# A change to a kernel

A Trainium2 kernel in raw Bass. Each change is traced through the code before it is run; then its result is given, and at the end why.

## The inputs

From the reference program:

~~~python
kernel_name = 'mk_flamingo_gated_d1_seqx_r8_4ef6cb'
~~~

The reference program's inputs, by name, type and shape:

~~~text
x: float32 [32, 128, 128]
ctx_1024: float32 [32, 120, 128]
mask_Bx1x1xS2_ik0: int32 [32, 1, 1, 120]
g_xattn: float32 [1]
g_ffn: float32 [1]
L0_xattn_Wq: float32 [128, 128]
L0_xattn_bq: float32 [128]
L0_xattn_Wk: float32 [128, 128]
L0_xattn_bk: float32 [128]
L0_xattn_Wv: float32 [128, 128]
L0_xattn_bv: float32 [128]
L0_ffn_w_up: float32 [512, 128]
L0_ffn_w_down: float32 [128, 512]
~~~

## The kernel

This version passes the check below. Parts that the changes do not touch are left out, as marked.

~~~python
from contextlib import ExitStack
import concourse.bass as bass
from concourse import mybir
F32 = mybir.dt.float32
F32R = mybir.dt.float32r
BF16 = mybir.dt.bfloat16
I32 = mybir.dt.int32
ALU = mybir.AluOpType
ACT = mybir.ActivationFunctionType
AX = mybir.AxisListType
B, S, D = 32, 128, 128
KV = 120
H, HD = 16, 8
F = 512
NB = 4
QUADS = B // NB
R = 4
PAIRS = 2
J = 4
FC = F // 128
FS = 3
LN_EPS = 1e-5
RMS_EPS = 1e-8
SCALE = float(HD) ** -0.5
VC = 32
MASKED_SCORE = -1e30
MASKED_EXP = -1e38
def flamingo_kernel(nc, x, context, mask, g_xattn, g_ffn, wq, bq, wk, bk, wv, bv, w_up, w_down, out):
    ctx = ExitStack()
    with ctx:
# ... lines 31 to 34 left out
        def sem(name):
            return ctx.enter_context(nc.semaphore(name))
        xs = sb("xs", [S, B + 1, D])
        ident = sb("ident", [128, 128])
        ident_b = sb("ident_b", [128, 128], BF16)
        ident_d = sb("ident_d", [128, 128])
        ones = sb("ones", [128, 128])
# ... lines 42 to 59 left out
        stats = sb("stats", [S, NB, 6])
        moments = sb("moments", [S, NB, 2])
        var_eps = sb("var_eps", [S, NB])
        rstd = sb("rstd", [S, NB])
        xn = sb("xn", [S, NB, D])
        xn_t = sb("xn_t", [D, NB * S])
        context_t = sb("context_t", [D, NB, KV])
        q_all = sb("q_all", [128, NB * S])
        k_all = [sb(f"k_all{p}", [128, NB * KV]) for p in range(2)]
        q_pairs = [sb(f"q_pairs{p}", [128, PAIRS, NB * S], F32R) for p in range(2)]
        q_diag = [sb(f"q_diag{p}", [128, R, NB * S]) for p in range(2)]
        k_rows = [sb(f"k_rows{p}", [128, PAIRS * R * NB * KV], F32R) for p in range(2)]
        k_pairs = [k.rearrange("p (u n c) -> p u n c", u=PAIRS, n=R) for k in (k_rows[0][:], k_rows[1][:])]
        v_blocks = [sb(f"v_blocks{p}", [KV, NB, H, VC]) for p in range(2)]
        neg_max = [sb(f"neg_max{p}", [S, R, 32], BF16) for p in range(2)]
# ... lines 75 to 78 left out
        att_t = sb("att_t", [128, 2, S])
# ... lines 80 to 115 left out
        ps_k = psum("ps_k", [128, R * 512])
        ps_q = psum("ps_q", [128, PAIRS * 512])
        ps_o = psum("ps_o", [128, 512])
        ps_p = psum("ps_p", [128, 512])
        k_bank = [ps_k[:, r * 512:(r + 1) * 512] for r in range(R)]
        down_bank = ps_q[:, 0:512]
# ... lines 122 to 127 stand in the diff
        ld_gates = sem("ld_gates")
        ld_qk_bias = sem("ld_qk_bias")
        ld_v_bias = sem("ld_v_bias")
# ... lines 131 to 136 left out
        ones_ok = sem("ones_ok")
        power_ok = sem("power_ok")
        vzero_ok = sem("vzero_ok")
        vones_ok = sem("vones_ok")
        pad_ok = [sem(f"pad_ok{p}") for p in range(2)]
        tanh_ok = sem("tanh_ok")
        gbias_ok = sem("gbias_ok")
# ... lines 144 to 149 left out
        expb_ok = sem("expb_ok")
# ... lines 151 to 153 left out
        stats_ok = sem("stats_ok")
        moments_ok = sem("moments_ok")
        vareps_ok = sem("vareps_ok")
        rstd_ok = sem("rstd_ok")
        xn_ok = sem("xn_ok")
        xb_ok = sem("xb_ok")
        xt_ps = sem("xt_ps")
        xt_ok = sem("xt_ok")
# ... lines 162 to 164 left out
        q_ok = sem("q_ok")
        k_ps = sem("k_ps")
        k_ok = sem("k_ok")
        v_ps = sem("v_ps")
# ... lines 169 to 174 stand in the diff
        rowsum_ok = sem("rowsum_ok")
        rowof_ok = sem("rowof_ok")
        maxt_ps = sem("maxt_ps")
        maxrows_ok = sem("maxrows_ok")
        st_ps = sem("st_ps")
        exp_ok = sem("exp_ok")
        o_ps = sem("o_ps")
        o_ok = sem("o_ok")
        t_ps = sem("t_ps")
        den_ok = sem("den_ok")
# ... lines 185 to 214 left out
        rms_ok = sem("rms_ok")
        rmse_ok = sem("rmse_ok")
        pairs_ok = sem("pairs_ok")
# ... lines 218 to 229 stand in the diff
        block = ctx.enter_context(nc.Block())
        def quads(eng, step):
            with eng.Fori(0, QUADS // 2 - 1) as it:
                for par in range(2):
                    step(it, par, 2)
            step(QUADS // 2 - 1, 0, 1)
            step(QUADS // 2 - 1, 1, 0)
# ... lines 237 to 260 stand in the diff
            sp.dma_start(mask_all[:], mask.rearrange("(q n) k -> q (n k)", n=NB)).then_inc(ld_mask_all, 16)
            sp.dma_start(mask_rows[:], mask).then_inc(ld_masks, 16)
# ... lines 263 to 270 stand in the diff
                for n in range(R):
                    sp.dma_start(k_pairs[par][2 * n::2 * R, u, n, :].bitcast(F32),
                                 k_all[par][64 * u + n:64 * u + 64:R, :]).then_inc((first_ok, rest_ok)[u][par], 16)
            def spread_mask(q, par):
                sp.dma_start(k_pairs[par][1::64].bitcast(F32).rearrange("p u n c -> p (u n) c"),
                             masked_rows[:, bass.ds(q, 1), :].to_broadcast([2, PAIRS * R, NB * KV])) \
                    .then_inc(first_ok[par], 16)
            sp.wait_ge(masked_ok, 1)
            for n in range(2):
                sp.dma_start(masked_rows[n:n + 1], masked[:]).then_inc(maskrow_ok, 16)
            sp.wait_ge(pad_ok[0], 3)
            sp.wait_ge(maskrow_ok, 32)
# ... lines 283 to 310 stand in the diff
                sp.dma_start(out[bass.ds(q * NB, NB)].rearrange("b s d -> s b d"),
                             xs[:, bass.ds(q * NB + 1, NB), :]).then_inc(st_out, 16)
            for b in (B - NB, B - NB // 2):
                sp.wait_ge(res_ok, RES0 + b + NB // 2)
                sp.dma_start(out[b:b + NB // 2].rearrange("b s d -> s b d"), xs[:, b + 1:b + 1 + NB // 2, :]) \
                    .then_inc(st_out, 16)
            sp.wait_ge(st_out, 16 * (QUADS + 1))
        @block.gpsimd
        def _(pool):
            pool.memset(ident[:], 0.0).then_inc(ident_zero, 1)
            pool.wait_ge(ident_zero, 1)
            pool.affine_select(out=ident[:], in_=ident[:], compare_op=ALU.not_equal, fill=1.0, base=0,
                               pattern=[[-1, 128]], channel_multiplier=1).then_inc(ident_ok, 1)
            pool.memset(k_rows[0][:].bitcast(F32), 0.0).then_inc(pad_ok[0], 1)
# ... lines 325 to 327 left out
            def deviations(q):
                pool.wait_ge(vareps_ok, q + 1)
                pool.tensor_tensor(rstd[:], var_eps[:], minus_half[:, 0:NB], ALU.pow).then_inc(rstd_ok, 1)
            def add_bias(q):
                pool.wait_ge(xn_ok, NB * (q + 1))
                pool.tensor_tensor(xs[:, bass.ds(q * NB + 1, NB), :], xs[:, bass.ds(q * NB + 1, NB), :],
                                   gated_bias[:].rearrange("p (o n) -> p o n", o=1).to_broadcast([S, NB, D]),
                                   ALU.add).then_inc(xb_ok, 1)
            def exp_biases(q, par):
                pool.tensor_copy(exp_bias_quad[par][:], exp_bias[:, bass.ds(q * NB, NB)]).then_inc(bquad_ok, 1)
            def value_ones(par):
                pool.memset(bass.AP(v_blocks[par], 16, [[NB * H * VC, KV], [2 * VC, NB * H // 2], [VC + 1, 2]]), 1.0) \
                    .then_inc(vones_ok, 1)
            pool.wait_ge(power_ok, 3)
            deviations(0)
            pool.memset(ones[:], 1.0).then_inc(ones_ok, 1)
            deviations(1)
            pool.wait_ge(vzero_ok, 1)
            value_ones(0)
            pool.wait_ge(expb_ok, 1)
            exp_biases(0, 0)
# ... lines 349 to 361 stand in the diff
                pool.tensor_tensor(root[:, cols], var2[:, cols], half[:, cols], ALU.pow).then_inc(root_ok, 1)
                pool.wait_ge(moments2_ok, 5 * n + 5)
                pool.tensor_tensor(root_eps[:, cols], var2_eps[:, cols], half[:, cols], ALU.pow) \
                    .then_inc(root_ok, 1)
            def step(k, par, ahead):
                q = 2 * k + par
                if ahead:
                    pool.wait_ge(exp_ok, PAIRS * NB * q + EXP0)
# ... lines 370 to 379 stand in the diff
                    pool.tensor_tensor(h_lo[par][:, c, :], act_h[par][:, c, :], h_hi[par][:, c, :].bitcast(F32),
                                       ALU.subtract).then_inc(hlo_ok, 1)
            low_parts(0, 0)
            roots(2)
            low_parts(1, 1)
            def stage(k, par, ahead):
# ... lines 386 to 389 left out
                pool.tensor_tensor(rms_eps[:], rms[:], eps[:], ALU.add).then_inc(rmse_ok, 1)
                if ahead >= 2:
                    low_parts(q + 2, par)
            quads_deep(pool, stage)
        @block.scalar
        def _(act):
# ... lines 396 to 400 left out
            act.activation(ident_b[:], ident[:], ACT.Copy).then_inc(ident_b_ok, 1)
# ... lines 402 to 414 left out
            def evacuate(task, q, par, bank):
                if task == XT:
                    act.wait_ge(xt_ps, q + 1)
                    act.activation(xn_t[:], bank, ACT.Copy).then_inc(xt_ok, 1)
                elif task == CT:
                    act.wait_ge(ct_ps, q + 1)
                    act.activation(context_t[:].rearrange("p b k -> p (b k)"), bank[:, 0:NB * KV], ACT.Copy) \
                        .then_inc(ct_ok, 1)
                elif task == QP:
                    act.wait_ge(q_ps, q + 1)
                    act.activation(q_all[:], bank, ACT.Identity, bias=qk_bias[:, 0:1]).then_inc(q_ok, 1)
                elif task == KP:
                    act.wait_ge(k_ps, q + 1)
                    act.activation(k_all[par][:], bank[:, 0:NB * KV], ACT.Identity, bias=qk_bias[:, 1:2]) \
                        .then_inc(k_ok, 1)
                else:
                    act.wait_ge(vzero_ok, 1 + par)
                    act.wait_ge(v_ps, q + 1)
                    act.activation(bass.AP(v_blocks[par], 0, [[NB * H * VC, KV], [2 * VC, NB * H // 2],
                                                              [VC + HD, 2], [1, HD]]),
                                   bank[0:KV].rearrange("p (m a i) -> p m a i", a=2, i=HD), ACT.Copy) \
                        .then_inc(v_ok, 1)
            act.wait_ge(bias_ok, 1)
            for task, q, bank in first_tasks:
                evacuate(task, q, q, bank)
# ... lines 440 to 447 stand in the diff
                act.activation(y_hi[:], ps_p[:], ACT.Copy).then_inc(yhi_ok, 1)
# ... lines 449 to 462 stand in the diff
                    t = NB * q + b
# ... lines 464 to 487 stand in the diff
            quads(act, step)
            out_of_bank(B)
            def gelus(q, par):
                for c in range(FC):
                    act.wait_ge(up_ps, FC * q + c + 1)
                    act.activation(act_h[par][:, c, :], k_bank[c], ACT.Gelu).then_inc(gelu_ok, 1)
# ... lines 494 to 513 left out
        def _(pe):
# ... lines 515 to 525 left out
            def prepare(task, q, k, par, bank):
                if task == XT:
                    pe.wait_ge(xn_ok, NB * (q + 1))
                    for b in range(NB):
                        mm = pe.transpose(bank[:, b * S:(b + 1) * S], xn[:, b, :], ident[:])
                    mm.then_inc(xt_ps, 1)
                elif task == CT:
                    pe.wait_ge(ld_ctx[par], 16 * (k + 1))
                    for b in range(NB):
                        mm = pe.transpose(bank[:, b * KV:(b + 1) * KV], context_in[:, par, b, :], ident[0:KV, 0:KV])
                    mm.then_inc(ct_ps, 1)
                elif task == QP:
                    pe.wait_ge(xt_ok, q + 1)
                    pe.matmul(bank, w_t[:, 0, :], xn_t[:], start=True, stop=True).then_inc(q_ps, 1)
                elif task == KP:
                    pe.wait_ge(ct_ok, q + 1)
                    pe.matmul(bank[:, 0:NB * KV], w_t[:, 1, :], context_t[:].rearrange("p b k -> p (b k)"),
                              start=True, stop=True).then_inc(k_ps, 1)
                else:
                    pe.wait_ge(ct_ok, q + 1)
                    for b in range(NB):
                        mm = pe.matmul(bank[0:KV, b * D:(b + 1) * D], context_t[:, b, :], w_t[:, 2, :],
                                       start=True, stop=True)
                    mm.then_inc(v_ps, 1)
            def by_query(b, par, u):
                for s in range(2):
                    rows = slice(64 * s, 64 * s + 64)
                    mm = pe.matmul(ps_q[:, s * 512:s * 512 + R * KV], q_pairs[par][rows, u, b * S:(b + 1) * S],
                                   k_pairs[par][rows, u, :, b * KV:(b + 1) * KV], start=True, stop=True)
                mm.then_inc(s_ps, 1)
            def by_key(b, par):
                for r in range(R):
                    rows = slice(32 * r, 32 * r + 32)
# ... lines 559 to 566 stand in the diff
                        rows = slice(32 * r, 32 * r + R)
                        mm = pe.matmul(k_bank[r][0:KV, n * S:(n + 1) * S], row_of[rows, n, :], max_rows[rows, :],
                                       start=False, stop=(n == R - 1))
                mm.then_inc(st_ps, 1)
            def products(b, par, u):
                for a in range(2):
                    for j in range(J):
                        h = 8 * u + 2 * j + a
                        mm = pe.matmul(ps_o[32 * j:32 * j + 32, u * S:(u + 1) * S], v_blocks[par][:, b, h, :],
                                       probs[b % 2][:, h // R, h % R, :], start=(a == 0), stop=(a == 1))
                return mm
# ... lines 578 to 584 stand in the diff
            for task, q, bank in first_tasks:
                if (task, q) == (CT, 1):
                    pe.wait_ge(v_ok, 1)
                prepare(task, q, 0, q, bank)
# ... lines 589 to 602 stand in the diff
                mm = pe.matmul(ps_o[:, n * S:(n + 1) * S], ones[:], ones[:], start=True, stop=True)
            mm.then_inc(o_ps, O0)
# ... lines 605 to 639 stand in the diff
            def step(k, par, ahead):
                q = 2 * k + par
                for b in range(NB):
# ... lines 643 to 670 stand in the diff
                            pe.wait_ge(tern_ok, n + 1)
                            for c in range(FC):
                                mm = pe.transpose(bank[:, c * 128:(c + 1) * 128], tern[:, n, c * 128:(c + 1) * 128],
# ... lines 674 to 692 stand in the diff
            quads(pe, step)
            def up(q):
                pe.wait_ge(yhi_ok, q + 1)
                pe.wait_ge(ylo_ok, q + 1)
                for c in range(FC):
                    w = wu_t[:, c * 128:(c + 1) * 128]
                    pe.wait_ge(gelu_ok, FC * q + c + 1)
                    pe.matmul(k_bank[c], w, y_hi[:], start=True, stop=False)
                    pe.matmul(k_bank[c], w, y_lo[:], start=False, stop=True).then_inc(up_ps, 1)
            def sum_squares(b, par):
                return pe.matmul(ps_o[:, b:b + 1], square_sum[:, par, b * S:(b + 1) * S],
                                 ones[:, 0:1], start=True, stop=True)
            def down(q, par, last=False):
# ... lines 706 to 711 left out
                if last:
                    for b in range(NB):
                        mm = sum_squares(b, par)
                    mm.then_inc(ssq_ps, 1)
                for c in range(FS):
# ... lines 717 to 719 left out
                    mm = pe.matmul(down_bank, wd_t[:, c, :], h_lo[par][:, c, :], start=False, stop=(c == FS - 1))
                    if c < FS - 1 and not last:
                        sum_squares(c, par)
                mm.then_inc(down_ps, 1)
                if not last:
                    for b in range(FS - 1, NB):
                        mm = sum_squares(b, par)
                    mm.then_inc(ssq_ps, 1)
            def turn_out(q):
                pe.wait_ge(ft_ok, FT0 + q + 1)
                pe.wait_ge(res_ok, RES0 + NB * q)
                for b in range(NB):
                    mm = pe.transpose(back_bank[:, b * D:(b + 1) * D], ffn_t[:, b * S:(b + 1) * S], ident[:])
                mm.then_inc(back_ps, 1)
            up(0)
            turn_back(B)
# ... lines 736 to 742 left out
                    turn_y(q + 2)
                down(q, par, last=(ahead == 0))
                turn_out(q)
# ... lines 746 to 776 stand in the diff
                dve.tensor_tensor(att[:].rearrange("p (m a i) -> p m a i", a=2, i=HD),
                                  turned[:, :, 0:2 * HD].rearrange("p m (a i) -> p m a i", a=2),
                                  inv_den[:].rearrange("p (m a o) -> p m a o", a=2, o=1).to_broadcast([S, H // 2, 2, HD]),
                                  ALU.mult).then_inc(att_ok, 1)
            def residual(t):
                dve.wait_ge(att_ok, t + 1)
                dve.tensor_tensor(xs[:, t, :], xs[:, t, :], att[:], ALU.add).then_inc(x2_ok, 1)
            def measure(t):
                dve.wait_ge(x2_ok, X20 + t + 1)
                dve.bn_stats(stats2[:, t], xs[:, t, :]).then_inc(stats2_ok, 1)
            dve.memset(var2[:], 0.0)
            for n in range(2):
                dve.memset(neg_max[n][:], 0.0).then_inc(maxzero_ok, 1)
# ... lines 790 to 798 stand in the diff
            dve.tensor_copy(mask_rows_f[:], mask_rows[:]).then_inc(maskf_ok, 1)
            dve.wait_ge(rstd_ok, 1)
            for b in range(NB):
                dve.tensor_scalar(xn[:, b, :], xs[:, b + 1, :], moments[:, b, 0:1],
                                  rstd[:, b:b + 1], ALU.subtract, ALU.mult).then_inc(xn_ok, 1)
            dve.wait_ge(maskt_ps, 1)
            dve.tensor_scalar(exp_bias[:], ps_o[0:KV, 0:B], 0.0, MASKED_EXP, ALU.is_equal, ALU.mult).then_inc(expb_ok, 1)
# ... lines 806 to 828 stand in the diff
                dve.wait_ge(ld_ffn, 32)
                for n in range(2):
                    dve.tensor_reduce(abs_sum[:, n:n + 1], raws[n], AX.X, ALU.add, apply_absolute_value=True) \
                        .then_inc(abs_ok, 1)
            def weights_below():
                dve.wait_ge(abs_ps, 1)
                dve.tensor_scalar(thresh[:], ps_p[:, 0:2], 1.0 / (F * D), 0.5, ALU.mult, ALU.mult).then_inc(thresh_ok, 1)
                dve.tensor_scalar(neg_thresh[:], ps_p[:, 0:2], 1.0 / (F * D), -0.5, ALU.mult, ALU.mult) \
# ... lines 837 to 840 left out
            def ternary_weights(n):
                dve.wait_ge(neg_ok, n + 1)
                dve.scalar_tensor_tensor(out=tern[:, n, :], in0=raws[n], scalar=thresh[:, n:n + 1],
                                         in1=tern_neg[:, n, :], op0=ALU.is_gt, op1=ALU.subtract) \
                    .then_inc(tern_ok, 1)
            def moments_of(n):
# ... lines 847 to 849 left out
                dve.tensor_tensor(mean2[:, cols], even[:, :, 1], odd[:, :, 1], ALU.add).then_inc(moments2_ok, 1)
                dve.tensor_tensor(mean_gap[:, cols], even[:, :, 1], odd[:, :, 1], ALU.subtract).then_inc(moments2_ok, 1)
# ... lines 852 to 854 left out
                dve.scalar_tensor_tensor(out=mean_gap[:, cols], in0=mean_gap[:, cols], scalar=0.25,
                                         in1=mean_gap[:, cols], op0=ALU.mult, op1=ALU.mult).then_inc(gap_ok, 1)
                dve.wait_ge(gap_ok, 2 * n + 2)
                dve.scalar_tensor_tensor(out=var2[:, cols], in0=var2[:, cols], scalar=1.0 / D, in1=mean_gap[:, cols],
                                         op0=ALU.mult, op1=ALU.add).then_inc(moments2_ok, 1)
                dve.wait_ge(moments2_ok, 5 * n + 4)
                dve.tensor_scalar(var2_eps[:, cols], var2[:, cols], LN_EPS, None, ALU.add).then_inc(moments2_ok, 1)
            def scales_of(n):
                cols = SEGMENTS[n]
                dve.wait_ge(root_ok, 2 * n + 2)
                dve.scalar_tensor_tensor(out=ffn_den[:, cols], in0=root_eps[:, cols], scalar=RMS_EPS,
                                         in1=root[:, cols], op0=ALU.mult, op1=ALU.add).then_inc(den2_ok, 1)
                dve.wait_ge(den2_ok, n + 1)
                dve.reciprocal(ffn_scale[:, cols], ffn_den[:, cols]).then_inc(scale2_ok, 1)
            def norm(q):
                for b in range(NB):
                    dve.tensor_scalar(y[:, b, :], xs[:, q * NB + b + 1, :],
                                      mean2[:, bass.ds(q * NB + b + 1, 1)], ffn_scale[:, bass.ds(q * NB + b + 1, 1)],
                                      ALU.subtract, ALU.mult).then_inc(y_ok, 1)
            def low_part(q):
                dve.wait_ge(yhi_ok, q + 1)
                dve.tensor_tensor(y_lo[:], ps_p[:], y_hi[:].bitcast(F32), ALU.subtract).then_inc(ylo_ok, 1)
            def step(k, par, ahead):
                q = 2 * k + par
# ... lines 879 to 898 stand in the diff
                        weight_sums()
                    if ahead == 0 and b == 0:
                        weights_below()
                        moments_of(1)
                    if ahead == 0 and b == 1:
                        ternary_weights(0)
                        ternary_weights(1)
                    if ahead == 0 and b == 2:
                        scales_of(0)
                        scales_of(1)
                        dve.wait_ge(scale2_ok, 1)
                        norm(0)
                    if ahead == 0 and b == 3:
                        low_part(0)
                        norm(1)
            quads_deep(dve, step)
# ... lines 915 to 944 left out
            def mean_squares(q):
                dve.wait_ge(ssq_ps, q + 1)
                dve.tensor_scalar(mean_sq[:], ps_o[:, 0:NB], 1.0 / F, None, ALU.mult) \
                    .then_inc(meansq_ok, 1)
            def stage(k, par, ahead):
# ... lines 950 to 956 stand in the diff
                    high_parts(q + 2, par)
                dve.wait_ge(rmse_ok, q + 1)
# ... lines 959 to 964 left out
                dve.wait_ge(back_ps, q + 1)
                for b in range(NB):
# ... lines 967 to 973 stand in the diff
            quads_deep(dve, stage)
_INS = ["x", "ctx_1024", "mask_Bx1x1xS2_ik0", "g_xattn", "g_ffn", "L0_xattn_Wq", "L0_xattn_bq", "L0_xattn_Wk",
# ... lines 976 to 992 left out
~~~

## The check

Each version is built for the chip and then run in the instruction-level simulator with its race detector on. The run must end, and the outputs must be finite and agree with the reference within bounds. A version can fail by a data race, a semaphore race, a deadlock, NaN or inf, wrong values, a read of memory that it has not written, or a refusal by the build. The simulator fills memory that was never written with NaN and refuses most reads of bytes that still belong to an earlier tile.

## Change 1, to the kernel above

~~~diff
--- before.py
+++ after.py
@@ -122,6 +122,7 @@
         back_bank = ps_q[:, 512:1024]
         turned_max = ps_o[:, 2 * S:3 * S]
         ld_x = [sem(f"ld_x{p}") for p in range(2)]
+        ld_x_late = [sem(f"ld_x_late{p}") for p in range(2)]
         ld_w = sem("ld_w")
         ld_masks = sem("ld_masks")
         ld_mask_all = sem("ld_mask_all")
@@ -169,6 +170,7 @@
         v_ok = sem("v_ok")
         first_ok = [sem(f"first_ok{p}") for p in range(2)]
         rest_ok = [sem(f"rest_ok{p}") for p in range(2)]
+        diag_ok = [sem(f"diag_ok{p}") for p in range(2)]
         s_ps = sem("s_ps")
         max_ok = sem("max_ok")
         maxzero_ok = sem("maxzero_ok")
@@ -218,12 +220,13 @@
         rinv_ok = sem("rinv_ok")
         res_ok = sem("res_ok")
         st_out = sem("st_out")
-        EXP0, O0, X20 = 1, 1, 1
+        EXP0, O0, T0, X20 = 1, 1, 1, 1
         GELU0, SUM0, MEANSQ0, FT0, RES0 = FC, 1, 1, 1, 1
         XT, CT, QP, KP, VP = "x", "context", "Q", "K", "V"
-        tasks_at = {0: ((VP, 1),), 1: ((CT, 2),), 2: ((XT, 2), (KP, 2)), 3: ((QP, 2),)}
+        before_products = {0: XT, 1: QP, 2: KP}
+        after_products = {0: CT, 3: VP}
         first_tasks = ((CT, 0, k_bank[0]), (XT, 0, ps_p[:]), (KP, 0, k_bank[1]), (QP, 0, k_bank[3]),
-                       (VP, 0, k_bank[2]), (CT, 1, k_bank[0]), (XT, 1, k_bank[1]))
+                       (VP, 0, k_bank[2]), (CT, 1, k_bank[0]), (XT, 1, k_bank[1]), (KP, 1, ps_p[:]))
         def by_dimension(ap):
             return ap.rearrange("p (r n i) -> p r i n", r=R, n=R)
         SEGMENTS = (slice(0, B + 1 - 2 * NB), slice(B + 1 - 2 * NB, B + 1 - NB), slice(B + 1 - NB, B + 1))
@@ -237,24 +240,25 @@
         def quads_deep(eng, step):
             with eng.Fori(0, QUADS // 2 - 2) as it:
                 for par in range(2):
-                    step(it, par, 3)
+                    step(it, par, 4)
             for last in range(4):
                 step(QUADS // 2 - 2 + last // 2, last % 2, 3 - last)
-        def spread_queries(eng, par):
+        def spread_pairs(eng, par):
             for u in range(PAIRS):
                 eng.dma_start(q_pairs[par][0::2, u, :].bitcast(F32), q_all[64 * u:64 * u + 64, :]) \
                     .then_inc(first_ok[par], 16)
+        def spread_diag(eng, par):
             for n in range(R):
-                eng.dma_start(q_diag[par][n::R, n, :], q_all[n::R, :]).then_inc(rest_ok[par], 16)
+                eng.dma_start(q_diag[par][n::R, n, :], q_all[n::R, :]).then_inc(diag_ok[par], 16)
         @block.sync
         def _(sp):
-            def load_x(q, par):
+            def load_x(q, loaded):
                 sp.dma_start(xs[:, bass.ds(q * NB + 1, NB), :], x[bass.ds(q * NB, NB)].rearrange("b s d -> s b d")) \
-                    .then_inc(ld_x[par], 16)
+                    .then_inc(loaded, 16)
             def load_context(q, par):
                 sp.dma_start(context_in[:, par], context[bass.ds(q * NB, NB)].rearrange("b k d -> k b d")) \
                     .then_inc(ld_ctx[par], 16)
-            load_x(0, 0)
+            load_x(0, ld_x[0])
             load_context(0, 0)
             for n, b in enumerate((bq, bk)):
                 sp.dma_start(qk_bias_raw[:, n:n + 1], b.rearrange("(p o) -> p o", o=1)).then_inc(ld_qk_bias, 16)
@@ -263,8 +267,9 @@
             for n, g in enumerate((g_xattn, g_ffn)):
                 sp.dma_start(gates[:, n:n + 1], g.rearrange("(o n) -> o n", o=1).to_broadcast([128, 1])) \
                     .then_inc(ld_gates, 16)
-            load_x(1, 1)
+            load_x(1, ld_x[1])
             load_context(1, 1)
+            load_x(2, ld_x_late[0])
             sp.dma_start(v_bias[:], bv.rearrange("(o n) -> o n", o=1).to_broadcast([128, D])).then_inc(ld_v_bias, 16)
             def spread_keys(q, par, u):
                 sp.wait_ge(k_ok, q + 1)
@@ -283,28 +288,34 @@
             spread_mask(0, 0)
             spread_keys(0, 0, 0)
             spread_keys(0, 0, 1)
-            load_x(2, 0)
+            load_x(3, ld_x_late[1])
             sp.wait_ge(ct_ps, 1)
             load_context(2, 0)
-            sp.wait_ge(pad_ok[1], 3)
+            sp.wait_ge(pad_ok[1], 2)
             spread_mask(1, 1)
             spread_keys(1, 1, 0)
             spread_keys(1, 1, 1)
+            sp.wait_ge(q_ok, 2)
+            spread_pairs(sp, 1)
+            sp.wait_ge(pad_ok[1], 3)
+            spread_diag(sp, 1)
             sp.dma_start(wu_raw[:], w_up.rearrange("(c p) d -> p c d", p=128)).then_inc(ld_ffn, 16)
             sp.dma_start(wd_raw[:], w_down).then_inc(ld_ffn, 16)
             def step(k, par, ahead):
                 q = 2 * k + par
-                if ahead:
-                    sp.wait_ge(q_ok, q + 2)
-                    spread_queries(sp, 1 - par)
-                if ahead == 3:
-                    load_x(q + 3, 1 - par)
+                if ahead >= 4:
+                    sp.wait_ge(xt_ps, q + 3)
+                    load_x(q + 4, ld_x_late[par])
+                if ahead >= 3:
                     sp.wait_ge(ct_ps, q + 2)
                     load_context(q + 3, 1 - par)
                 if ahead >= 2:
+                    sp.wait_ge(q_ok, q + 3)
+                    spread_pairs(sp, par)
                     spread_keys(q + 2, par, 0)
                     spread_mask(q + 2, par)
                     spread_keys(q + 2, par, 1)
+                    spread_diag(sp, par)
             quads_deep(sp, step)
             with sp.Fori(0, QUADS - 1) as q:
                 sp.wait_ge(res_ok, RES0 + NB * (q + 1))
@@ -349,13 +360,14 @@
             pool.wait_ge(xn_ok, 2 * NB)
             pool.memset(k_rows[1][:].bitcast(F32), 0.0).then_inc(pad_ok[1], 1)
             pool.memset(q_pairs[1][:].bitcast(F32), 1.0).then_inc(pad_ok[1], 1)
+            pool.memset(v_blocks[1][:], 0.0).then_inc(vzero_ok, 1)
+            deviations(2)
             pool.memset(q_diag[1][:], 0.0).then_inc(pad_ok[1], 1)
-            pool.memset(v_blocks[1][:], 0.0).then_inc(vzero_ok, 1)
-            pool.wait_ge(gbias_ok, 1)
-            add_bias(0)
-            add_bias(1)
             pool.wait_ge(vzero_ok, 2)
             value_ones(1)
+            pool.wait_ge(gbias_ok, 1)
+            for q in range(3):
+                add_bias(q)
             def roots(n):
                 cols = SEGMENTS[n]
                 pool.wait_ge(moments2_ok, 5 * n + 4)
@@ -370,10 +382,10 @@
                     exp_biases(q + 1, 1 - par)
                 if ahead < 2:
                     roots(1 - ahead)
-                if ahead == 2:
-                    deviations(q + 2)
-                    add_bias(q + 2)
-            quads(pool, step)
+                if ahead >= 3:
+                    deviations(q + 3)
+                    add_bias(q + 3)
+            quads_deep(pool, step)
             def low_parts(q, par):
                 for c in range(FS):
                     pool.wait_ge(hhi_ok, FS * q + c + 1)
@@ -440,8 +452,11 @@
                 if (task, q) == (QP, 0):
                     act.wait_ge(pad_ok[0], 3)
                     act.wait_ge(q_ok, 1)
-                    spread_queries(act, 0)
-            evacuate(KP, 1, 1, ps_p[:])
+                    spread_pairs(act, 0)
+                    spread_diag(act, 0)
+            act.wait_ge(diag_ok[0], 16 * R)
+            act.wait_ge(first_ok[0], 16 * (R + 1 + PAIRS))
+            evacuate(QP, 1, 1, ps_p[:])
             act.activation(gelu_warm[:], tanh_g[:, 0:1], ACT.Exp).then_inc(exp_ok, EXP0)
             def high_part(q):
                 act.wait_ge(yt_ps, q + 1)
@@ -449,14 +464,10 @@
             def out_of_bank(t):
                 act.wait_ge(o_ps, O0 + t)
                 act.activation(att_t[:].rearrange("p a s -> p (a s)"), ps_o[:, 0:2 * S], ACT.Copy).then_inc(o_ok, 1)
-            def maxima_to_rows(t):
-                act.wait_ge(maxt_ps, t + 1)
+            def maxima_to_rows():
                 act.activation(max_rows[:], turned_max, ACT.Copy).then_inc(maxrows_ok, 1)
-            maxima_to_rows(0)
-            def evacuate_late(q, par, ahead, b):
-                task, by = tasks_at[b][-1]
-                if by <= ahead:
-                    evacuate(task, q + by, (par + by) % 2, ps_p[:])
+            act.wait_ge(maxt_ps, 1)
+            maxima_to_rows()
             def step(k, par, ahead):
                 q = 2 * k + par
                 for b in range(NB):
@@ -464,24 +475,32 @@
                     if b == 0:
                         act.wait_ge(bquad_ok, q + 1)
                     act.wait_ge(st_ps, t + 1)
+                    late = (b - 1) % NB
+                    more = ahead >= (2 if b else 1)
                     for u in range(PAIRS):
                         act.activation(probs[b % 2][:, 2 * u:2 * u + 2].rearrange("p r n s -> p (r n s)"),
                                        ps_k[0:KV, u * 1024:(u + 1) * 1024], ACT.Exp,
                                        bias=exp_bias_quad[par][:, b:b + 1], scale=SCALE).then_inc(exp_ok, 1)
-                        if (b, u) == (3, 0) and ahead == 2:
+                        if u == 0 and (ahead or b < 3):
+                            act.wait_ge(t_ps, T0 + t)
+                            maxima_to_rows()
+                        if u == 0 and more and late == 0:
                             evacuate(XT, q + 2, par, ps_p[:])
+                    if more and late == 1:
+                        act.wait_ge(diag_ok[1 - par], 16 * R * (k + par + 1))
+                        evacuate(QP, q + 2, par, ps_p[:])
+                    if more and late == 2:
+                        evacuate(KP, q + 2, par, ps_p[:])
                     if ahead == 0 and b == 3:
                         for n, (dst, bank) in enumerate(((wu_t[:], ps_p[:]),
                                                          (wd_t[:].rearrange("p c d -> p (c d)"), down_bank))):
                             act.wait_ge(ternt_ps, n + 1)
                             act.activation(dst, bank, ACT.Copy).then_inc(ternt_ok, 1)
                     out_of_bank(t)
-                    if b:
-                        evacuate_late(q, par, ahead, b - 1)
-                    elif ahead:
-                        evacuate(QP, q + 1, 1 - par, ps_p[:])
-                    if ahead or b < 3:
-                        maxima_to_rows(t + 1)
+                    if more and late == 0:
+                        evacuate(CT, q + 2, par, ps_p[:])
+                    if more and late == 3:
+                        evacuate(VP, q + 1, 1 - par, ps_p[:])
                     if ahead == 0 and b == 3:
                         high_part(0)
                         act.activation(gelu_warm[:], tanh_g[:, 0:1], ACT.Gelu)
@@ -559,8 +578,8 @@
                     pe.matmul(k_bank[r][0:KV], k_all[par][rows, b * KV:(b + 1) * KV],
                               q_diag[par][rows, :, b * S:(b + 1) * S], start=True, stop=False)
             def turn_maxima(b):
-                pe.matmul(turned_max, neg_max[b % 2][:].rearrange("s r c -> s (r c)"), ident_b[:], start=True, stop=True) \
-                    .then_inc(maxt_ps, 1)
+                return pe.matmul(turned_max, neg_max[b % 2][:].rearrange("s r c -> s (r c)"), ident_b[:],
+                                 start=True, stop=True)
             def shift():
                 for n in range(R):
                     for r in range(R):
@@ -578,7 +597,7 @@
             def turn_back(t):
                 pe.wait_ge(o_ok, t + 1)
                 for n in range(2):
-                    mm = pe.transpose(ps_o[:, (2 + n) * S:(3 + n) * S], att_t[:, n, :], ident[:])
+                    mm = pe.transpose(ps_o[:, n * S:(n + 1) * S], att_t[:, n, :], ident[:])
                 mm.then_inc(t_ps, 1)
             pe.wait_ge(wt_ok, 3)
             pe.wait_ge(bias_ok, 1)
@@ -589,14 +608,18 @@
                 if (task, q) == (KP, 0):
                     pe.wait_ge(maskf_ok, 1)
                     pe.transpose(ps_o[0:KV, 0:B], mask_rows_f[:], ident[0:B, 0:B]).then_inc(maskt_ps, 1)
+            pe.wait_ge(k_ok, 2)
             warm_up(12)
             def first_of_quad(npar, times):
                 pe.wait_ge(first_ok[npar], 16 * (R + 1 + PAIRS) * times)
             def rest_of_quad(npar, times):
-                pe.wait_ge(rest_ok[npar], 16 * 2 * R * times)
+                pe.wait_ge(rest_ok[npar], 16 * R * times)
+            def diag_of_quad(npar, times):
+                pe.wait_ge(diag_ok[npar], 16 * R * times)
             first_of_quad(0, 1)
             by_query(0, 0, 0)
-            prepare(KP, 1, 0, 1, ps_p[:])
+            pe.wait_ge(xt_ok, 2)
+            prepare(QP, 1, 0, 1, ps_p[:])
             pe.wait_ge(ones_ok, 1)
             pe.wait_ge(expb_ok, 1)
             for n in range(2):
@@ -605,35 +628,38 @@
             rest_of_quad(0, 1)
             pe.wait_ge(max_ok, 1)
             by_query(0, 0, 1)
-            pe.wait_ge(xt_ok, 2)
+            diag_of_quad(0, 1)
             by_key(0, 0)
             pe.wait_ge(ident_b_ok, 1)
             pe.wait_ge(max_ok, 2)
-            turn_maxima(0)
+            turn_maxima(0).then_inc(maxt_ps, 1)
             by_query(1, 0, 0)
             pe.wait_ge(rowof_ok, 1)
             pe.wait_ge(maxrows_ok, 1)
             shift()
-            pe.wait_ge(k_ok, 2)
-            prepare(QP, 1, 0, 1, ps_p[:])
+            pe.wait_ge(q_ok, 2)
+            prepare(VP, 1, 0, 1, ps_p[:])
             pe.wait_ge(max_ok, 3)
             by_query(1, 0, 1)
             pe.wait_ge(max_ok, 4)
+            turn_maxima(1).then_inc(t_ps, T0)
             by_query(2, 0, 0)
+            pe.wait_ge(max_ok, 5)
+            by_query(2, 0, 1)
             def turn_y(q):
                 pe.wait_ge(y_ok, NB * (q + 1))
                 for b in range(NB):
                     mm = pe.transpose(ps_p[:, b * S:(b + 1) * S], y[:, b, :], ident[:])
                 mm.then_inc(yt_ps, 1)
             def next_task(task, q, k, par):
-                if task == VP:
-                    pe.wait_ge(q_ok, q + 1)
+                if task == XT:
+                    pe.wait_ge(v_ok, q)
                 elif task == CT:
-                    pe.wait_ge(v_ok, q)
-                elif task == XT:
+                    pe.wait_ge(xt_ok, q + 1)
+                elif task == QP:
                     pe.wait_ge(ct_ok, q + 1)
                 elif task == KP:
-                    pe.wait_ge(xt_ok, q + 1)
+                    pe.wait_ge(q_ok, q + 1)
                 else:
                     pe.wait_ge(k_ok, q + 1)
                 prepare(task, q, k, par, ps_p[:])
@@ -643,28 +669,29 @@
                     t = NB * q + b
                     pars = [(par + (b + n) // NB) % 2 for n in range(4)]
                     more = [ahead or b + n < NB for n in range(4)]
+                    pe.wait_ge(exp_ok, EXP0 + PAIRS * (t + 1))
+                    if more[1]:
+                        if b == 3:
+                            diag_of_quad(pars[1], k + par + 1)
+                        by_key((b + 1) % NB, pars[1])
+                        pe.wait_ge(maxrows_ok, t + 2)
+                        shift()
+                    if more[2]:
+                        pe.wait_ge(max_ok, PAIRS * (t + 3))
+                    if more[3]:
+                        if b == 1:
+                            first_of_quad(pars[3], k + par + 1)
+                        by_query((b + 3) % NB, pars[3], 0)
+                    pe.wait_ge(o_ok, t + 1)
+                    if more[2]:
+                        turn_maxima(b + 2)
+                    turn_back(t)
+                    if b in before_products and ahead >= 2:
+                        next_task(before_products[b], q + 2, k + 1, par)
                     if ahead == 0 and b == 0:
                         pe.wait_ge(v_ok, QUADS)
                         pe.wait_ge(abs_ok, 2)
                         pe.matmul(ps_p[:, 0:2], ones[:], abs_sum[:], start=True, stop=True).then_inc(abs_ps, 1)
-                    pe.wait_ge(exp_ok, EXP0 + PAIRS * (t + 1))
-                    if more[1]:
-                        by_key((b + 1) % NB, pars[1])
-                        pe.wait_ge(max_ok, PAIRS * (t + 2))
-                        pe.wait_ge(o_ok, t + 1)
-                        turn_maxima(b + 1)
-                    if more[2]:
-                        if b == 2:
-                            rest_of_quad(pars[2], k + par + 1)
-                        pe.wait_ge(max_ok, PAIRS * (t + 2) + 1)
-                        by_query((b + 2) % NB, pars[2], 1)
-                    if more[1]:
-                        pe.wait_ge(maxrows_ok, t + 2)
-                        shift()
-                    turn_back(t)
-                    for task, by in tasks_at[b][:1]:
-                        if by <= ahead:
-                            next_task(task, q + by, k + (par + by) // 2, (par + by) % 2)
                     if ahead == 0 and b == 2:
                         pe.wait_ge(max_ok, PAIRS * B)
                         for n, bank in enumerate((ps_p[:], down_bank)):
@@ -674,19 +701,20 @@
                                                   ident[:])
                             mm.then_inc(ternt_ps, 1)
                     pe.wait_ge(att_ok, t + 1)
+                    if more[2]:
+                        pe.wait_ge(maxrows_ok, t + 3)
                     if b == 0:
                         pe.wait_ge(v_ok, q + 1)
                     for u in range(PAIRS):
                         mm = products(b, par, u)
                     mm.then_inc(o_ps, 1)
-                    for task, by in tasks_at[b][1:]:
-                        if by <= ahead:
-                            next_task(task, q + by, k + (par + by) // 2, (par + by) % 2)
+                    if b in after_products and ahead >= 2:
+                        next_task(after_products[b], q + 2, k + 1, par)
                     if more[3]:
                         if b == 1:
-                            first_of_quad(pars[3], k + par + 1)
-                        pe.wait_ge(max_ok, PAIRS * (t + 3))
-                        by_query((b + 3) % NB, pars[3], 0)
+                            rest_of_quad(pars[3], k + par + 1)
+                        pe.wait_ge(max_ok, PAIRS * (t + 3) + 1)
+                        by_query((b + 3) % NB, pars[3], 1)
                     if ahead == 0 and b == 3:
                         pe.wait_ge(ternt_ok, 2)
                         turn_y(0)
@@ -746,31 +774,30 @@
             quads(pe, stage)
         @block.vector
         def _(dve):
-            def normalise(q, k, par, piece):
-                if piece == 0:
-                    dve.wait_ge(ld_x[par], 16 * (k + 1))
-                    for b in range(NB):
-                        dve.bn_stats(stats[:, b, :], xs[:, q * NB + b + 1, :]).then_inc(stats_ok, 1)
-                elif piece == 1:
-                    for b in range(NB):
-                        dve.bn_aggr(moments[:, b, :], stats[:, b, :]).then_inc(moments_ok, 1)
-                    dve.wait_ge(moments_ok, NB * (q + 1))
-                    dve.tensor_scalar(var_eps[:], moments[:, :, 1], LN_EPS, None, ALU.add).then_inc(vareps_ok, 1)
-                else:
-                    dve.wait_ge(rstd_ok, q + 1)
-                    dve.wait_ge(xt_ps, q)
-                    for b in range(NB):
-                        dve.tensor_scalar(xn[:, b, :], xs[:, q * NB + b + 1, :], moments[:, b, 0:1],
-                                          rstd[:, b:b + 1], ALU.subtract, ALU.mult).then_inc(xn_ok, 1)
+            def measure_x(q, loaded, times, batches):
+                dve.wait_ge(loaded, 16 * times)
+                for b in batches:
+                    dve.bn_stats(stats[:, b, :], xs[:, q * NB + b + 1, :]).then_inc(stats_ok, 1)
+            def moments_of_x(q):
+                for b in range(NB):
+                    dve.bn_aggr(moments[:, b, :], stats[:, b, :]).then_inc(moments_ok, 1)
+                dve.wait_ge(moments_ok, NB * (q + 1))
+                dve.tensor_scalar(var_eps[:], moments[:, :, 1], LN_EPS, None, ALU.add).then_inc(vareps_ok, 1)
+            def normalise(q, batches):
+                dve.wait_ge(rstd_ok, q + 1)
+                dve.wait_ge(xt_ps, q)
+                for b in batches:
+                    dve.tensor_scalar(xn[:, b, :], xs[:, q * NB + b + 1, :], moments[:, b, 0:1],
+                                      rstd[:, b:b + 1], ALU.subtract, ALU.mult).then_inc(xn_ok, 1)
             def maximum(t, b, u):
                 dve.wait_ge(s_ps, PAIRS * t + u + 1)
                 dve.tensor_reduce(neg_max[b % 2][:, 2 * u:2 * u + 2, 0:R],
                                   ps_q[:].rearrange("p (r c) -> p r c", r=2)[:, :, 0:R * KV]
                                   .rearrange("p r (n k) -> p r n k", n=R),
                                   AX.X, ALU.max, negate=True).then_inc(max_ok, 1)
-            turned = ps_o[:, 2 * S:4 * S].rearrange("p (m c) -> p m c", c=VC)
+            turned = ps_o[:, 0:2 * S].rearrange("p (m c) -> p m c", c=VC)
             def finish(t):
-                dve.wait_ge(t_ps, t + 1)
+                dve.wait_ge(t_ps, T0 + t + 1)
                 dve.reciprocal(inv_den[:].rearrange("p (m a) -> p m a", a=2), turned[:, :, 2 * HD:2 * HD + 2]) \
                     .then_inc(den_ok, 1)
                 dve.wait_ge(den_ok, t + 1)
@@ -790,9 +817,9 @@
             dve.memset(q_diag[0][:], 0.0).then_inc(pad_ok[0], 1)
             dve.memset(q_pairs[0][:].bitcast(F32), 1.0).then_inc(pad_ok[0], 1)
             dve.wait_ge(ld_x[0], 16)
-            normalise(0, 0, 0, 0)
+            measure_x(0, ld_x[0], 1, range(NB))
             dve.wait_ge(stats_ok, NB)
-            normalise(0, 0, 0, 1)
+            moments_of_x(0)
             dve.wait_ge(ld_mask_all, 16)
             dve.tensor_scalar(masked[:], mask_all[:], 0.0, MASKED_SCORE, ALU.is_equal, ALU.mult).then_inc(masked_ok, 1)
             dve.wait_ge(ld_masks, 16)
@@ -806,23 +833,28 @@
             dve.wait_ge(tanh_ok, 1)
             dve.wait_ge(ld_v_bias, 16)
             dve.tensor_scalar(gated_bias[:], v_bias[:], tanh_g[:, 0:1], None, ALU.mult).then_inc(gbias_ok, 1)
-            normalise(1, 0, 1, 0)
+            measure_x(1, ld_x[1], 1, range(NB))
             dve.wait_ge(stats_ok, 2 * NB)
-            normalise(1, 0, 1, 1)
+            moments_of_x(1)
             dve.tensor_reduce(row_sum[:], ident[:].rearrange("p (r c) -> p c r", r=R)[:, 0:R], AX.X, ALU.add) \
                 .then_inc(rowsum_ok, 1)
-            normalise(1, 0, 1, 2)
+            normalise(1, range(NB))
             dve.wait_ge(rowsum_ok, 1)
             dve.tensor_copy(row_of[:], row_sum[:].rearrange("p (n o) -> p n o", o=1).to_broadcast([128, R, KV])) \
                 .then_inc(rowof_ok, 1)
             dve.memset(mean_gap[:], 0.0).then_inc(gelu_ok, GELU0)
             dve.memset(xs[:, 0, :], 0.0).then_inc(x2_ok, X20)
             dve.wait_ge(maxzero_ok, 2)
-            for t in range(2):
-                maximum(t, t, 0)
-                maximum(t, t, 1)
+            maximum(0, 0, 0)
+            measure_x(2, ld_x_late[0], 1, range(NB))
+            maximum(0, 0, 1)
+            dve.wait_ge(stats_ok, 3 * NB)
+            maximum(1, 1, 0)
+            moments_of_x(2)
+            maximum(1, 1, 1)
             maximum(2, 2, 0)
-            normalise(2, 1, 0, 0)
+            normalise(2, range(NB))
+            maximum(2, 2, 1)
             dve.wait_ge(x2_ok, X20)
             raws = [wu_raw[:].rearrange("p c d -> p (c d)"), wd_raw[:]]
             def weight_sums():
@@ -879,20 +911,26 @@
                 for b in range(NB):
                     t = NB * q + b
                     finish(t)
-                    if ahead or b < 2:
-                        maximum(t + 2, b + 2, 1)
+                    if ahead or b < 1:
+                        maximum(t + 3, b + 3, 0)
                     if b == 1:
                         dve.wait_ge(xb_ok, q + 1)
                     residual(t)
+                    if ahead >= 3 and b == 0:
+                        measure_x(q + 3, ld_x_late[1 - par], k + par + 1, (0, 1))
+                    if ahead >= 3 and b == 3:
+                        normalise(q + 3, (2, 3))
+                    if ahead >= 3 and b == 1:
+                        dve.wait_ge(stats_ok, NB * (q + 4))
+                    if ahead or b < 1:
+                        maximum(t + 3, b + 3, 1)
                     measure(t)
-                    if ahead >= 2 and b == 0:
-                        dve.wait_ge(stats_ok, NB * (q + 3))
-                    if ahead or b < 1:
-                        maximum(t + 3, b + 3, 0)
-                    if ahead >= 2 and b < 2:
-                        normalise(q + 2, k + 1, par, b + 1)
-                    if ahead == 3 and b == 3:
-                        normalise(q + 3, k + 1 + par, 1 - par, 0)
+                    if ahead >= 3 and b == 0:
+                        measure_x(q + 3, ld_x_late[1 - par], k + par + 1, (2, 3))
+                    if ahead >= 3 and b == 1:
+                        moments_of_x(q + 3)
+                    if ahead >= 3 and b == 2:
+                        normalise(q + 3, (0, 1))
                     if ahead == 1 and b == 1:
                         moments_of(0)
                     if ahead == 1 and b == 2:
@@ -950,7 +988,7 @@
                 q = 2 * k + par
                 if ahead:
                     mean_squares(q)
-                if ahead == 3:
+                if ahead >= 3:
                     dve.wait_ge(yt_ps, q + 3)
                     norm(q + 3)
                 if ahead >= 2:
@@ -967,7 +1005,7 @@
                     dve.scalar_tensor_tensor(out=xs[:, q * NB + b + 1, :], in0=back_bank[:, b * D:(b + 1) * D],
                                              scalar=rms_inv[:, b:b + 1], in1=xs[:, q * NB + b + 1, :],
                                              op0=ALU.mult, op1=ALU.add).then_inc(res_ok, 1)
-                if ahead == 3:
+                if ahead >= 3:
                     low_part(q + 3)
                 if ahead >= 2:
                     add_squares(q + 2, par)
~~~

### Trace

1. Hunks in order.
- Semaphores `ld_x_late`, `diag_ok` and constant `T0` are added. Tasks become `before_products`/`after_products`, and (KP,1) moves into `ps_p` in `first_tasks`.
- `quads_deep` passes 4 in its loop. `spread_queries` splits into pairs (`first_ok`) and diag (`diag_ok`).
- SP: `x` is loaded four quads ahead, and pairs and diag are spread two ahead.
- Pool: order of pads, `deviations(2)`, three `add_bias`, and `quads_deep`.
- ACT: QP(1) evacuates late, and maxima are read between the two exps behind `t_ps`.
- PE: `turn_back` moves to `ps_o[0:2S]`. `turn_maxima` runs two ahead and `by_query` three ahead for both u.
- DVE: `normalise` is split in pieces for q+3, and `maximum` runs three ahead.

2. Trip counts. QUADS=8: the deep loop gives q=0..3 ahead 4, then q=4..7 ahead 3,2,1,0. `load_x(q+4)` ends at quad 7. DVE and Pool `ahead >= 3` cover quads 3..7, with 0..2 in the prologue. ACT and PE `ahead >= 2` cover q=0..5, so tasks reach quad 7. VP(7) evacuates at q=6, b=0 with ahead 1. All quads are covered once.

3. Does `ld_x_late` mix two loads? Quad 2 gives `[0]`=16, and quad 4 is issued at q=0 after `xt_ps>=3`, which follows the measuring of quad 2. The wait for quad 4 at q=1 is 16·(0+1+1)=32. Quad 3 waits 16 on `[1]` at q=0; quad 5 waits 32 at q=2 and is loaded at q=1 after `xt_ps>=4`. Counts and ordering agree.

4. Spread counts. First: one mask, four key and two pair DMAs, `16*(R+1+PAIRS)`. Rest: `16*R`. Diag: `16*R`. ACT's wait `diag_ok[1-par] >= 16*R*(k+par+1)`: q=0 wants quad 1, 64; q=1 wants quad 2 on `[0]`, 128. Both match. The next increments on each semaphore come after q_ok or k_ok values that follow PE's waits.

5. Can QP(q+2) overwrite `q_all` while the pair DMAs of q+1 read it? ACT waits only for diag. PE's QP task stands at b=1, after `first_of_quad(pars[3], k+par+1)` in the same b, and ACT waits `q_ps`. So the pair DMAs have landed. In the prologue ACT waits `first_ok[0]` explicitly.

6. Can SP overwrite `q_pairs[par]`, `k_pairs[par]` or `q_diag[par]` early? The last `by_query` of quad q is at b=0 (batch 3, both u), before QP at b=1, and `q_ok >= q+3` follows. `by_key(3)` runs at b=2 before KP, and `spread_diag` follows the wait `k_ok >= q+3`. The same KP order protects `k_all[par]`. Matmuls complete in program order by the Trainium skill, "TensorE: Matmul & The Clock Gate".

7. `ps_p` chain: XT waits VP of the previous quad (`v_ok, q`), CT waits xt_ok, QP ct_ok, KP q_ok, VP k_ok. In the prologue KP(1), QP(1), VP(1) wait xt_ok through QP(0), k_ok 2, and q_ok 2. Each evacuation precedes the next write. `context_t` is rewritten by CT(q+2) only after VP(q+1) was evacuated.

8. Scores. `by_query(t+3,0)` waits `max_ok` 2(t+3), and u=1 waits 2(t+3)+1. At t=0 these are 6 and 7, and the prologue makes exactly 6. `neg_max` for t+3 shares a slot with t+1, whose `turn_maxima` ran in step t-1, before the query of t+3. The last maximum is t+3=31 at t=28.

9. `ps_o`, PE against ACT. PE writes maxima t+2 after `o_ok >= t+1` and after `maxrows_ok >= t+2`, so both ACT reads have ended. `products(t)` waits `maxrows_ok >= t+3`; ACT's count after its step t+1 is t+3. At t=30 `more[2]` is false and ACT at t=31 reads no maxima. `turn_back` gives `t_ps` = T0+t+1, which both `finish(t)` and ACT step t+1 want. `finish(32)` wants 34: 1 plus 33 turns.

10. `ps_o`, DVE against ACT. Once `t_ps` reaches T0+t+1, DVE reads columns 0:2S in `finish(t)` and ACT reads `turned_max` in its step t+1. Does anything order them? ACT waits only `st_ps` and `t_ps` (at b=0 also `bquad_ok`), so these two reads of one bank may overlap. No bytes change, so a data race by bytes is absent. The Trainium skill, page "PSUM — Partial Sum Buffer", counts read against read on one bank and quadrant as a collision on the chip. Whether the detector reports two reads is not stated. This remains an open risk.

11. Cycle check for t=0. PE waits exp_ok 3. ACT gets st_ps 1, t_ps 1 (from `turn_maxima(1)`), exp, exp, `out_of_bank(0)` on O0, then VP(1). PE then has maxrows 2, o_ok 1, turns, and XT(2) on v_ok 2, which ACT supplies. For `products(0)`, maxrows 3 needs ACT t=1: st_ps 2 was given by the shift at PE t=0, and t_ps 2 by `turn_back(0)`. ACT's XT evacuation needs only XT(2). DVE `maximum(3,0)` is served before `turn_back(0)`. No cycle forms.

12. Later b values: QP and KP evacuate after the second exp, with the tasks issued before the previous products. VP waits k_ok from ACT b=3. At b=3 DVE's `normalise` needs rstd_ok q+4 and Pool's `deviations(q+3)` needs exp_ok 8q+1 and vareps q+4, issued at b=1. No waiting circle.

13. Pool prologue. `deviations(2)` precedes the `q_diag[1]` memset. Its vareps 3 needs maximum(1,1,0), which needs quad 0 queries only; SP's pairs for quad 1 need `pad_ok[1]` 2, already given. Diag of quad 1 is wanted first in step 0. `value_ones(1)` precedes `exp_biases(1)` on Pool, whose earlier work it follows before ACT and products of quad 1. The three `add_bias` wait xn_ok 4, 8, 12; DVE waits `xb_ok` before touching a quad.

14. DVE pieces: stats_ok 4(q+4) is waited at b=1 after batches 0..3 at b=0. `var_eps` and `rstd` are rewritten only after normalise of q+2. `xn` waits `xt_ps >= q+3`. At the tail, abs sums use `ps_p` after v_ok 8, and `down_bank` is taken after max_ok 64.

15. Weighing. Semaphore counts, reuse of slots and the chain of tasks all close. The riskiest new access is ACT's maxima read after `t_ps`; against PE it is closed by `pe.wait_ge(maxrows_ok, t + 3)` before products. Only its overlap with DVE's read of the same bank stays open, and it could appear as a bank conflict. A pass is the more likely forecast.

Verdict before the run: it passes the check (chance of passing: 75 in 100).

### Result

The version failed with a data race.

~~~text
PsumBankConflict: PSUM bank conflict (core 0): Activation READ(ps_o) and the earlier DVE READ(ps_o) both use PSUM bank 6, partitions 0-31, and nothing orders them: the earlier instruction is DVE instruction #59 and engine Activation is only synchronized with DVE instructions through #58.
Prior Instruction I-2336 : DVE Reciprocal wait:S[t_ps]>=R[DVE_tmp_2333] out=[dt.float32@inv_den_set:[[16, 128], [1, 16]]] in=[dt.float32@ps_o_set+16:[[512, 128], [32, 8], [1, 2]]]  update:S[den_ok]++1
Current Instruction I-595 : ACT Activation wait:S[t_ps]>=R[Activation_tmp_590] out=[dt.bfloat16@max_rows_set:[[128, 128], [1, 128]]] in=[dt.float32@ps_o_set+256:[[512, 128], [1, 128]], 0, 1, 0] func=ActivationFunctionType.Copy  update:S[maxrows_ok]++1
~~~

## Trying a fix

Step 10 found this: bank 6 holds `ps_o`; ACT instruction I-595 is the `max_rows` copy, DVE I-2336 the reciprocal in `finish`. At ACT step `t`, `att_ok >= t` orders the copy after `finish(t - 1)`; PE's `maxrows_ok` wait already protects `finish(t)`.

~~~diff
--- before.py
+++ after.py
@@ -484,4 +484,5 @@
                         if u == 0 and (ahead or b < 3):
                             act.wait_ge(t_ps, T0 + t)
+                            act.wait_ge(att_ok, t)
                             maxima_to_rows()
                         if u == 0 and more and late == 0:
~~~

`att_ok` reaches `t` when `finish(t - 1)` has ended both its reads, so the two engines no longer share the bank. At step 0 the wait wants 0. No circle should form: `finish(t - 1)` needs `turn_back(t - 1)`, which ACT already awaits, and DVE work of earlier steps. The next increment follows PE's own `att_ok` wait. A second fault hidden behind this early stop is the main risk; a pass is more likely. Chance of passing: 82 in 100.

The patched version passed the check.

The run confirms the patch: with `act.wait_ge(att_ok, t)` the check passes, deadlock and semaphore races included; the patched version was not run on a chip. It cures the fault, since `att_ok` follows the second read in `finish` too. It gives up the overlap of ACT's `turned_max` copy, and the second exp behind it, with `finish(t - 1)`. The `t_ps` wait beside it is now implied from step 1 on.

## Why change 1 failed

The deciding rule is on the Trainium skill's page "PSUM — Partial Sum Buffer": two engines reading one bank × quadrant at once collide, reads included. By that page a chip raises an error, and colliding readers mostly get wrong data. Before the change, PE's `att_ok` wait of the previous step preceded the next maxima turn, and its `maxrows_ok` wait before `shift()` preceded `turn_back(t)`.

The trace in hindsight. Step 10 found the pair, asked "Does anything order them?" and answered that the reads "may overlap", then left it: "Whether the detector reports two reads is not stated." That treated a located fault as open. The skill page it cites names read against read as a collision, so the unordered pair could already collide on the chip. The check's text does not name bank conflicts; the result shows that the detector reports this one and that it counts as a data race.

Step 9 had the shared value in hand: T0+t+1 is what "both `finish(t)` and ACT step t+1 want".

Step 15 is right that `pe.wait_ge(maxrows_ok, t + 3)` closes the maxima read against PE, and that the overlap with DVE stays open. Its forecast of a pass is what was wrong. It should have ranked the unordered pair as a failure instead of giving a pass the better odds.

To carry over. When a change leaves the accesses of two engines to one PSUM bank and 32-partition quadrant unordered, as two waits for the same semaphore value do here, count them as a conflict unless a further wait orders them, even when both are reads and their columns are disjoint.
